# A change to a kernel

A Trainium2 kernel in Tile for eight cores. Each change is traced through the code before it is run; then its result is given, and at the end why.

## The inputs

From the reference program:

~~~python
kernel_name = 'mk_recurrent_d1_jaxref_r8_9f6400'
~~~

The reference program's inputs, by name, type and shape, before any split over the cores:

~~~text
L0_attn_x: bfloat16 [8, 256, 256]
L0_attn_w_dq: bfloat16 [192, 256]
L0_attn_w_uq: bfloat16 [256, 192]
L0_attn_w_dkv: bfloat16 [64, 256]
L0_attn_w_uk: bfloat16 [256, 64]
L0_attn_w_uv: bfloat16 [256, 64]
L0_attn_w_qr: bfloat16 [1024, 192]
L0_attn_w_kr: bfloat16 [1024, 256]
L0_attn_w_out: bfloat16 [256, 256]
L0_ffn_Wq: bfloat16 [256, 256]
L0_ffn_Wk: bfloat16 [256, 256]
L0_ffn_Wv: bfloat16 [256, 256]
L0_ffn_Wo: bfloat16 [256, 256]
L0_ffn_w_ln1: bfloat16 [256]
L0_ffn_w_ln2: bfloat16 [256]
L0_ffn_Wr: bfloat16 [8, 256]
L0_ffn_Wg: bfloat16 [8, 512, 256]
L0_ffn_Wu: bfloat16 [8, 512, 256]
L0_ffn_Wd: bfloat16 [8, 256, 512]
~~~

## The kernel

This version passes the check below.

~~~python
import ml_dtypes
import numpy as np
from concourse import mybir
import concourse.bass as bass
FP = mybir.dt.float32
BF = mybir.dt.bfloat16
AF = mybir.ActivationFunctionType
OP = mybir.AluOpType
N_WARM = 7
R_LO, R_HI = 2.0 ** -60, 2.0 ** 60
C = 112
def input_shard_spec():
    return {"L0_attn_x": (("core_a", "core_b", "hbm"), None, None)}
def _rope_tables():
    t = np.arange(256, dtype=np.float32)
    inv = (1.0 / 10000.0 ** (np.arange(0, 64, 2, dtype=np.float32) / 64)).astype(np.float32)
    f = t[:, None] * inv[None, :]
    c = np.concatenate([np.cos(f)] * 2, axis=-1)
    s = np.concatenate([-np.sin(f), np.sin(f)], axis=-1)
    tab = np.stack([c, s], axis=1)
    return np.ascontiguousarray(tab.reshape(2, 128, 2, 64).transpose(1, 0, 2, 3).reshape(128, 256)).astype(ml_dtypes.bfloat16)
def kernel(tc, ins, outs):
    nc = tc.nc
    tab_d = nc.inline_tensor(_rope_tables(), name="rope_tab")
    id_d = nc.inline_tensor(np.eye(128).astype(ml_dtypes.bfloat16), name="ident_tab")
    cst_d = nc.inline_tensor(np.concatenate([np.triu(np.ones((128, 128)), 1), np.tile(np.where(np.arange(1, 3 * C + 1) <= 256, np.arange(1, 3 * C + 1), -1), (128, 1))], 1).astype(ml_dtypes.bfloat16), name="cst_tab")
    with tc.sbuf_pool(name="w", bufs=1) as wp, tc.sbuf_pool(name="a", bufs=1) as ap, tc.psum_pool(name="ps", bufs=1) as pp:
        with tc.manual_schedule():
            _body(tc, nc, ins, outs[0], wp, ap, pp, tab_d, id_d, cst_d)
def _body(tc, nc, ins, out, wp, ap, pp, tab_d, id_d, cst_d):
    V, S, G, T, SY = nc.vector, nc.scalar, nc.gpsimd, nc.tensor, nc.sync
    def bank(name, tag="bank", bufs=6):
        return pp.tile([128, 512], FP, name=name, tag=tag, bufs=bufs)
    def bbank(name):
        return pp.tile([128, 1024], BF, name=name, tag="bank", bufs=6)
    x_sb = ap.tile([128, 2, 256], BF, name="x_sb")
    SY.dma_start(out=x_sb[:], in_=ins["L0_attn_x"][0].rearrange("(c p) e -> p c e", p=128))
    def nat(eng, name, src, c, p=128):
        t = wp.tile([p, c, src.shape[1]], BF, name=name)
        eng.dma_start(out=t[:], in_=src.rearrange("(c p) e -> p c e", p=p))
        return t
    wq_n = nat(S, "wq_n", ins["L0_ffn_Wq"], 2)
    ident = wp.tile([128, 128], BF, name="ident")
    SY.dma_start(out=ident[:], in_=id_d[:])
    wk_n = nat(SY, "wk_n", ins["L0_ffn_Wk"], 2)
    wv_n = nat(SY, "wv_n", ins["L0_ffn_Wv"], 2)
    S.preload_act_table(AF.Sqrt)
    wln = wp.tile([128, 2, 2], BF, name="wln")
    with nc.allow_non_contiguous_dma(reason="tiny"):
        G.dma_start(out=wln[:, 0, :], in_=ins["L0_ffn_w_ln1"].rearrange("(c p) -> p c", p=128))
    tab = wp.tile([128, 2, 2, 64], BF, name="tab")
    SY.dma_start(out=tab[:].rearrange("p a b c -> p (a b c)"), in_=tab_d[:])
    wd_n = wp.tile([128, 2, 256], BF, name="wd_n")
    SY.dma_start(out=wd_n[0:64, 0, :], in_=ins["L0_attn_w_dq"][0:64, :])
    SY.dma_start(out=wd_n[64:128, 0, :], in_=ins["L0_attn_w_dkv"][:, :])
    SY.dma_start(out=wd_n[:, 1, :], in_=ins["L0_attn_w_dq"][64:192, :])
    wukv_n = wp.tile([128, 2, 2, 128], BF, name="wukv_n")
    wuq_n = wp.tile([128, 2, 256], BF, name="wuq_n")
    G.memset(wukv_n[:, :, :, 0:64], 0.0)
    G.memset(wuq_n[:, :, 64:128], 0.0)
    G.dma_start(out=wukv_n[:, 0, :, 64:128], in_=ins["L0_attn_w_uk"].rearrange("(c p) e -> p c e", p=128))
    G.dma_start(out=wukv_n[:, 1, :, 64:128], in_=ins["L0_attn_w_uv"].rearrange("(c p) e -> p c e", p=128))
    G.dma_start(out=wuq_n[:, :, 0:64], in_=ins["L0_attn_w_uq"][:, 0:64].rearrange("(c p) e -> p c e", p=128))
    G.dma_start(out=wuq_n[:, :, 128:256], in_=ins["L0_attn_w_uq"][:, 64:192].rearrange("(c p) e -> p c e", p=128))
    wo_n = nat(G, "wo_n", ins["L0_ffn_Wo"], 2)
    cst = wp.tile([128, 128 + 3 * C], BF, name="cst")
    G.dma_start(out=cst[:], in_=cst_d[:])
    upper, iota = cst[:, 0:128], cst[:, 128:128 + 3 * C]
    wlnb = wp.tile([128, 256], BF, name="wlnb")
    G.dma_start(out=wlnb[:], in_=ins["L0_ffn_w_ln2"].rearrange("(a e) -> a e", a=1).to_broadcast([128, 256]))
    wr_n = wp.tile([8, 256], BF, name="wr_n")
    G.dma_start(out=wr_n[:], in_=ins["L0_ffn_Wr"][:, :])
    wout_n = nat(G, "wout_n", ins["L0_attn_w_out"], 2)
    wkrT = wp.tile([128, 2, 1024], BF, name="wkrT")
    wqrA = wp.tile([128, 1, 1024], BF, name="wqrA")
    wqrB = wp.tile([128, 1, 1024], BF, name="wqrB")
    SY.dma_start_transpose(out=wkrT[:], in_=ins["L0_attn_w_kr"][:, :])
    wgp, wup, wdp = [], [], []
    def moe_w(ep, parts="gud"):
        if "g" in parts:
            g_ = wp.tile([128, 2, 1024], BF, name=f"wg{ep}")
            SY.dma_start_transpose(out=g_[:], in_=ins["L0_ffn_Wg"][2 * ep:2 * ep + 2].rearrange("e i h -> (e i) h"))
            wgp.append(g_)
        if "u" in parts:
            u_ = wp.tile([128, 2, 1024], BF, name=f"wu{ep}")
            SY.dma_start_transpose(out=u_[:], in_=ins["L0_ffn_Wu"][2 * ep:2 * ep + 2].rearrange("e i h -> (e i) h"))
            wup.append(u_)
        if "d" in parts:
            d_ = wp.tile([128, 4, 512], BF, name=f"wd{ep}")
            SY.dma_start_transpose(out=d_[:], in_=ins["L0_ffn_Wd"][2 * ep:2 * ep + 2].rearrange("e h i -> (e h) i"))
            wdp.append(d_)
    moe_w(0)
    SY.dma_start_transpose(out=wqrA[:], in_=ins["L0_attn_w_qr"][:, 0:128])
    SY.dma_start_transpose(out=wqrB[:], in_=ins["L0_attn_w_qr"][:, 64:192])
    moe_w(1)
    wsrc = wp.tile([128, 512], BF, name="wsrc")
    V.memset(wsrc[:].bitcast(FP), 0.0)
    ones = wp.tile([128, 128], BF, name="ones")
    V.memset(ones[:], 1.0)
    nhalf = wp.tile([128, 4], FP, name="nhalf")
    V.memset(nhalf[:], -0.5)
    wqP = wp.tile([128, 2, 16, 32], BF, name="wqP")
    wkP = wp.tile([128, 2, 16, 32], BF, name="wkP")
    qtok = ap.tile([128, 2, 16, 128], BF, name="qtok")
    ktok = ap.tile([128, 2, 16, 128], BF, name="ktok")
    v2 = ap.tile([128, 2, 16, 17], BF, name="v2")
    v1 = ap.tile([128, 2, 16, 17], BF, name="v1")
    for t_ in (wqP, wkP):
        V.memset(t_[:, :, :, 16:32].bitcast(FP).rearrange("p a b c -> p (a b) c"), 0.0)
    for t_ in (v2, v1):
        V.memset(t_[:, :, :, 16:17], 1.0)
    for t_ in (ktok, qtok):
        G.memset(t_[:, :, :, 80:128].bitcast(FP).rearrange("p a b c -> p (a b) c"), 0.0)
    def warm(n, w=512):
        for _ in range(n):
            p = bank("warm")
            T.matmul(p[:, 0:w], lhsT=wsrc[:, 0:128], rhs=wsrc[:, 0:w], start=True, stop=True)
    def fill(n, w=512):
        ps = bank("fill", tag="acc", bufs=1)
        for _ in range(n):
            T.matmul(ps[:, 0:w], lhsT=wsrc[:, 0:128], rhs=wsrc[:, 0:w], start=True, stop=True, skip_group_check=True)
    warm(N_WARM)
    def cp(eng, o, i_):
        if eng is S:
            S.copy(o, i_)
        else:
            eng.tensor_copy(o, i_)
    def wtrans(dst, src, c, p, eng, name, pad=False):
        ps = bbank(name)
        m = c * p
        for kt in range(2):
            for j in range(c):
                T.transpose(ps[:, kt * m + j * p:kt * m + (j + 1) * p], src[:, j, kt * 128:(kt + 1) * 128], ident[0:p, 0:p])
        if pad:
            cp(eng, dst[:, :, :, 0:16].rearrange("p k h d -> p (k h) d"), ps[:, 0:2 * m].rearrange("p (h d) -> p h d", d=16))
        else:
            cp(eng, dst[:].rearrange("p k m -> p (k m)"), ps[:, 0:2 * m])
    st = ap.tile([128, 2, 6], FP, name="st")
    mv = ap.tile([128, 2, 2], FP, name="mv")
    for tt in range(2):
        V.bn_stats(st[:, tt, :], x_sb[:, tt, :])
    for tt in range(2):
        V.bn_aggr(mv[:, tt, :], st[:, tt, :])
    ve = ap.tile([128, 4], FP, name="ve")
    V.tensor_scalar(ve[:, 2:4], mv[:, :, 1], 1.0 + 1e-5, 1e-10, op0=OP.mult, op1=OP.add)
    V.tensor_scalar(ve[:, 0:2], mv[:, :, 1], 1e-5, None, op0=OP.add)
    rs = ap.tile([128, 4], FP, name="rs")
    S.activation(rs[:], ve[:], AF.Sqrt)
    S.preload_act_table(AF.Exp)
    V.reciprocal(rs[:], rs[:])
    rstd, rr = rs[:, 0:2], rs[:, 2:4]
    xn = ap.tile([128, 2, 256], FP, name="xn")
    xnb = ap.tile([128, 2, 256], BF, name="xnb")
    xn1 = ap.tile([128, 2, 256], BF, name="xn1")
    xnT = ap.tile([128, 2, 256], BF, name="xnT")
    xn1T = ap.tile([128, 2, 256], BF, name="xn1T")
    for tt in range(2):
        V.tensor_scalar(xn1[:, tt, :], x_sb[:, tt, :], mv[:, tt, 0:1], rr[:, tt:tt + 1], op0=OP.subtract, op1=OP.mult)
    wvT = wp.tile([128, 2, 256], BF, name="wvT")
    wtrans(wqP, wq_n, 2, 128, V, "tq", pad=True)
    wtrans(wkP, wk_n, 2, 128, V, "tk", pad=True)
    def transpose_tok(dst, src, wcol, name):
        ps = [bbank(name)]
        ps.append(bbank(name) if wcol is not None else ps[0])
        o = [0, 0 if wcol is not None else 256]
        for kt in range(2):
            for tt in range(2):
                T.transpose(ps[kt][:, o[kt] + tt * 128:o[kt] + (tt + 1) * 128], src[:, tt, kt * 128:(kt + 1) * 128], ident[:])
        if wcol is not None:
            V.tensor_scalar(dst[:, 0, :], ps[0][:, 0:256], wcol[:, 0:1], None, op0=OP.mult)
            S.activation(dst[:, 1, :], ps[1][:, 0:256], AF.Copy, scale=wcol[:, 1:2])
        else:
            V.tensor_copy(dst[:].rearrange("p a b -> p (a b)"), ps[0][:, 0:512])
    wlf = wp.tile([128, 2, 2], FP, name="wlf")
    V.tensor_copy(wlf[:, 0, :], wln[:, 0, :])
    transpose_tok(xn1T, xn1, wlf[:, 0, :], "tx1")
    qk2T = ap.tile([128, 4, 512], BF, name="qk2T")
    def qk2(b, eng):
        p = bank("qk")
        pk = bank("qk") if eng is None else p
        for (w_, o) in ((wqP, 0), (wkP, 256)):
            d_ = pk if o else p
            for kt in range(2):
                lh = w_[:, kt, 4 * b:4 * b + 4, :].rearrange("p s c -> p (s c)")
                T.matmul(d_[:, o:o + 256], lhsT=lh, rhs=xn1T[:, kt, :], start=(kt == 0 and (o == 0 or eng is None)), stop=(kt == 1), skip_group_check=True)
        if eng is None:
            S.copy(qk2T[:, b, 0:256], p[:, 0:256])
            V.tensor_copy(qk2T[:, b, 256:512], pk[:, 256:512])
        else:
            cp(eng, qk2T[:, b, :], p[:])
    def make_v(dst, lhs_fn, nk, rhs_fn, name, eng):
        p = bank(name)
        for tt in range(2):
            for kt in range(nk):
                T.matmul(p[:, tt * 256:(tt + 1) * 256], lhsT=lhs_fn(kt, tt), rhs=rhs_fn(kt), start=(kt == 0 and tt == 0), stop=(kt == nk - 1), skip_group_check=True)
        cp(eng, dst[:, :, :, 0:16].rearrange("p t h d -> p (t h) d"), p[:].rearrange("p (h d) -> p h d", d=16))
    rall = ap.tile([128, 4, 16], FP, name="rall")
    def attention(kf, qf, vt, scale, o_sb, name, tags, lag, gs):
        pts = {}
        state = {}
        def av(h):
            if h % 8 == 0:
                state["acc"] = bank(f"{name}acc", tag=tags[h // 8], bufs=1)
            acc = state["acc"]
            pT, hh = pts[h]
            c = (h % 8) * 17
            T.matmul(acc[:, c:c + 17], lhsT=pT[:, hh, 0:128], rhs=vt[:, 0, h, :], start=True, stop=True)
            T.matmul(acc[:, 136 + c:136 + c + 17], lhsT=pT[:, hh, 128:256], rhs=vt[:, 0, h, :], start=True, stop=False)
            T.matmul(acc[:, 136 + c:136 + c + 17], lhsT=pT[:, hh, 256:384], rhs=vt[:, 1, h, :], start=False, stop=True)
            if h % 8 == 7:
                g = h // 8
                a4 = acc[:, 0:272].rearrange("p (t h d) -> p t h d", t=2, d=17)
                rec = rall[:, (0 if name == "f" else 2) + g, :].rearrange("p (t h) -> p t h", t=2)
                V.reciprocal(rec, a4[:, :, :, 16])
                V.tensor_tensor(o_sb[:, :, g * 128:(g + 1) * 128].rearrange("p t (h d) -> p t h d", d=16), a4[:, :, :, 0:16],
                                rec.unsqueeze(3).to_broadcast([128, 2, 8, 16]), op=OP.mult)
        ng = 16 // gs
        def scores(g, parts=None):
            for js in (parts or (range(gs),)):
                sc = {j: bank(f"{name}sc") for j in js}
                for j in js:
                    T.matmul(sc[j][:, 0:256], lhsT=kf(gs * g + j, 0), rhs=qf(gs * g + j, 0, 256), start=True, stop=True)
                for j in js:
                    T.matmul(sc[j][:, 256:384], lhsT=kf(gs * g + j, 1), rhs=qf(gs * g + j, 128, 256), start=True, stop=True)
                for j in js:
                    if j % 2 == 0:
                        pT = ap.tile([128, 2, 384], BF, name=f"{name}pT", tag="pT", bufs=8)
                    S.activation(pT[:, j % 2, :], sc[j][:, 0:384], AF.Exp, scale=scale)
                    pts[gs * g + j] = (pT, j % 2)
                    if j % 2 == 1:
                        dg = pT[:].rearrange("p h (b q) -> p h b q", b=3)[:, :, 0:3:2, :]
                        G.affine_select(dg, dg, pattern=[[0, 2], [0, 2], [1, 128]], compare_op=OP.is_ge, fill=0.0, base=0, channel_multiplier=-1)
        def values(g):
            for j in range(gs):
                av(gs * g + j)
        def steps():
            for g in range(ng + lag):
                if g < ng:
                    scores(g)
                if g >= lag:
                    values(g - lag)
                yield
        return scores, values, steps()
    def out_proj1(o_sb, name):
        oT = ap.tile([128, 2, 2, 128], BF, name=f"{name}oT")
        for tt in range(2):
            pt = bbank(f"{name}ot")
            for kt in range(2):
                T.transpose(pt[:, kt * 128:(kt + 1) * 128], o_sb[:, tt, kt * 128:(kt + 1) * 128], ident[:])
            cp(V if name == "f" else S, oT[:, tt].rearrange("p a b -> p (a b)"), pt[:, 0:256])
        return oT
    def out_proj2(oT, wT, name):
        prs = []
        for tt in range(2):
            pr = bank(f"{name}pr")
            for kt in range(2):
                T.matmul(pr[:, 0:256], lhsT=oT[:, tt, kt, :], rhs=wT[:, kt, :], start=(kt == 0), stop=(kt == 1))
            prs.append(pr)
        return prs
    wdT = wp.tile([128, 2, 256], BF, name="wdT")
    wukvT = wp.tile([128, 2, 256], BF, name="wukvT")
    wuqT = wp.tile([128, 2, 256], BF, name="wuqT")
    woutT = wp.tile([128, 2, 256], BF, name="woutT")
    woT = wp.tile([128, 2, 256], BF, name="woT")
    cA = ap.tile([128, 256], BF, name="cA")
    cB = ap.tile([128, 256], BF, name="cB")
    qT = ap.tile([128, 16, 256], BF, name="qT")
    kT = ap.tile([128, 16, 256], BF, name="kT")
    def lat(d_, a, eng):
        p = bank("pc")
        for kt in range(2):
            T.matmul(p[:, 0:256], lhsT=wdT[:, kt, a:a + 128], rhs=xnT[:, kt, :], start=(kt == 0), stop=(kt == 1))
        cp(eng, d_[:], p[:, 0:256])
    def b_kv(eng):
        p = bbank("pwu")
        for kv in range(2):
            for c in range(2):
                T.transpose(p[:, kv * 256 + c * 128:kv * 256 + (c + 1) * 128], wukv_n[:, kv, c, :], ident[:])
        cp(eng, wukvT[:].rearrange("p a b -> p (a b)"), p[:, 0:512])
    def b_q(eng):
        p = bbank("pwq")
        for ab in range(2):
            for c in range(2):
                T.transpose(p[:, ab * 256 + c * 128:ab * 256 + (c + 1) * 128], wuq_n[:, c, ab * 128:(ab + 1) * 128], ident[:])
        cp(eng, wuqT[:].rearrange("p a b -> p (a b)"), p[:, 0:512])
    def tok_step(isq, tt):
        tok, tT = (qtok, qT) if isq else (ktok, kT)
        ts = slice(tt * 128, (tt + 1) * 128)
        raw = ap.tile([128, 16, 64], BF, name="raw", bufs=3)
        rot = ap.tile([128, 16, 64], BF, name="rot", bufs=3)
        def mm(hf):
            p = bank("pq")
            cs = slice(hf * 512, (hf + 1) * 512)
            if isq:
                T.matmul(p[:], lhsT=cA[:, ts], rhs=wqrA[:, 0, cs], start=True, stop=False)
                T.matmul(p[:], lhsT=cB[:, ts], rhs=wqrB[:, 0, cs], start=False, stop=True)
            else:
                for kt in range(2):
                    T.matmul(p[:], lhsT=xnT[:, kt, ts], rhs=wkrT[:, kt, cs], start=(kt == 0), stop=(kt == 1))
            cp(S, raw[:, hf * 8:(hf + 1) * 8, :].rearrange("p a b -> p (a b)"), p[:])
        def content(eng=V):
            p = bank("pcn")
            if isq:
                T.matmul(p[:, 0:256], lhsT=cA[:, ts], rhs=wuqT[:, 0, :], start=True, stop=False)
                T.matmul(p[:, 0:256], lhsT=cB[:, ts], rhs=wuqT[:, 1, :], start=False, stop=True)
            else:
                T.matmul(p[:, 0:256], lhsT=cA[:, ts], rhs=wukvT[:, 0, :], start=True, stop=True)
            cp(eng, tok[:, tt, :, 64:80], p[:, 0:256].rearrange("p (h d) -> p h d", d=16))
        def rotate(e0=G, e1=V):
            for hf, eng in ((0, e0), (1, e1)):
                sb = tab[:, tt, 1, hf * 32:hf * 32 + 32].unsqueeze(1).to_broadcast([128, 16, 32])
                eng.tensor_tensor(rot[:, :, hf * 32:hf * 32 + 32], raw[:, :, 32 - hf * 32:64 - hf * 32], sb, op=OP.mult)
        def cosm(eng=V):
            cosb = tab[:, tt, 0, :].unsqueeze(1).to_broadcast([128, 16, 64])
            eng.tensor_tensor(tok[:, tt, :, 0:64], raw[:], cosb, op=OP.mult)
        def late(eng=V):
            eng.tensor_tensor(tok[:, tt, :, 0:64], tok[:, tt, :, 0:64], rot[:], op=OP.add)
            SY.dma_start_transpose(out=tT[:, :, ts], in_=tok[:, tt].rearrange("p h c -> p (h c)"))
        return mm, content, rotate, cosm, late
    o2_sb = ap.tile([128, 2, 256], BF, name="o2_sb")
    o1_sb = ap.tile([128, 2, 256], BF, name="o1_sb")
    P_, A_, _ = attention(
        lambda h, kb: qk2T[32 * (h % 4):32 * (h % 4) + 16, h // 4, 256 + kb * 128:256 + (kb + 1) * 128],
        lambda h, a, b: qk2T[32 * (h % 4):32 * (h % 4) + 16, h // 4, a:b],
        v2, 0.25, o2_sb, "f", ("acc", "y"), 1, 4)
    _, _, att1 = attention(
        lambda h, kb: kT[0:80, h, kb * 128:(kb + 1) * 128],
        lambda h, a, b: qT[0:80, h, a:b],
        v1, float(1.0 / np.sqrt(80.0)), o1_sb, "m", ("acc", "acc"), 3, 2)
    def run(gen, n):
        for _ in range(n):
            next(gen, None)
    k0 = tok_step(False, 0)
    k1 = tok_step(False, 1)
    q0 = tok_step(True, 0)
    q1 = tok_step(True, 1)
    halves = (range(0, 2), range(2, 4))
    qk2(0, None)
    qk2(1, V)
    P_(0)
    qk2(2, V)
    for tt in range(2):
        V.tensor_scalar(xnb[:, tt, :], x_sb[:, tt, :], mv[:, tt, 0:1], rstd[:, tt:tt + 1], op0=OP.subtract, op1=OP.mult)
    wtrans(wvT, wv_n, 2, 128, V, "tv")
    P_(1, halves)
    transpose_tok(xnT, xnb, None, "tx")
    P_(2, halves[:1])
    qk2(3, V)
    make_v(v2, lambda kt, tt: xn1T[:, kt, tt * 128:(tt + 1) * 128], 2, lambda kt: wvT[:, kt, :], "v2p", V)
    P_(2, halves[1:])
    P_(3, halves)
    for tt in range(2):
        V.tensor_scalar(xn[:, tt, :], x_sb[:, tt, :], mv[:, tt, 0:1], rstd[:, tt:tt + 1], op0=OP.subtract, op1=OP.mult)
    A_(0)
    wtrans(wdT, wd_n, 2, 128, V, "td")
    A_(1)
    b_kv(V)
    lat(cA, 0, V)
    A_(2)
    lat(cB, 128, V)
    wtrans(woT, wo_n, 2, 128, V, "two")
    A_(3)
    G.memset(wqrA[64:128, 0, :], 0.0)
    k0[0](0)
    x2 = ap.tile([128, 2, 256], FP, name="x2")
    sq = ap.tile([128, 2, 256], BF, name="sq")
    ss = ap.tile([128, 2], FP, name="ss")
    oTf = out_proj1(o2_sb, "f")
    b_q(V)
    prs = out_proj2(oTf, woT, "f")
    k0[0](1)
    for tt in range(2):
        V.tensor_tensor(x2[:, tt, :], prs[tt][:, 0:256], xn[:, tt, :], op=OP.add)
    wrT = wp.tile([128, 2, 8], BF, name="wrT")
    S.activation(sq[:, 0, :], x2[:, 0, :], AF.Square, scale=1.0 / 16, accum_out=ss[:, 0:1])
    k1[0](0)
    k1[0](1)
    V.scalar_tensor_tensor(sq[:, 1, :], in0=x2[:, 1, :], scalar=1.0 / 256, in1=x2[:, 1, :], op0=OP.mult, op1=OP.mult, accum_out=ss[:, 1:2])
    r2 = ap.tile([128, 2], FP, name="r2")
    x2w = ap.tile([128, 2, 256], FP, name="x2w")
    G.tensor_scalar(ss[:], ss[:], 1e-5, None, op0=OP.add)
    G.tensor_tensor(r2[:], ss[:], nhalf[:, 0:2], op=OP.pow)
    V.tensor_tensor(x2w[:], x2[:], wlnb[:].unsqueeze(1).to_broadcast([128, 2, 256]), op=OP.mult)
    pw = bbank("pw")
    for kt in range(2):
        T.transpose(pw[:, kt * 8:kt * 8 + 8], wr_n[:, kt * 128:(kt + 1) * 128], ident[0:8, 0:8])
    V.tensor_copy(wrT[:].rearrange("p a b -> p (a b)"), pw[:, 0:16])
    k0[1]()
    k0[2]()
    fill(2)
    xn2 = ap.tile([128, 2, 256], BF, name="xn2")
    xn2T = ap.tile([128, 2, 256], BF, name="xn2T")
    V.tensor_scalar(xn2[:, 0, :], x2w[:, 0, :], r2[:, 0:1], None, op0=OP.mult)
    S.activation(xn2[:, 1, :], x2w[:, 1, :], AF.Copy, scale=r2[:, 1:2])
    q0[0](0)
    q0[0](1)
    k0[3]()
    transpose_tok(xn2T, xn2, None, "tx2")
    moe_w(2)
    q0[2](G, G)
    k1[1]()
    fill(2)
    def logits():
        pl = bank("pl")
        for tt in range(2):
            for kt in range(2):
                T.matmul(pl[:, tt * 8:tt * 8 + 8], lhsT=xn2T[:, kt, tt * 128:(tt + 1) * 128], rhs=wrT[:, kt, :], start=(kt == 0 and tt == 0), stop=(kt == 1), skip_group_check=True)
        return pl
    pl = logits()
    cw = ap.tile([128, 2, 8], BF, name="cw")
    posm = ap.tile([128, 2, 8], FP, name="posm")
    cnt = ap.tile([128, 8], FP, name="cnt")
    ovi = ap.tile([1, 1], mybir.dt.int32, name="ovi")
    def route_a(pl, mid=None):
        top = ap.tile([128, 2, 8], FP, name="top")
        lg = pl[:, 0:16].rearrange("p (a b) -> p a b", a=2)
        for tt in range(2):
            V.max(top[:, tt, :], lg[:, tt, :])
        mk = ap.tile([128, 2, 8], BF, name="mk")
        V.tensor_tensor(mk[:], lg, top[:, :, 1:2].to_broadcast([128, 2, 8]), op=OP.is_ge)
        df = ap.tile([128, 2, 8], FP, name="df")
        V.tensor_tensor(df[:], lg, top[:, :, 0:1].to_broadcast([128, 2, 8]), op=OP.subtract)
        ex = ap.tile([128, 2, 8], FP, name="ex")
        S.activation(ex[:], df[:], AF.Exp)
        if mid is not None:
            mid()
        po = bank("po")
        T.matmul(po[:, 0:16], lhsT=upper, rhs=mk[:].rearrange("p a b -> p (a b)"), start=True, stop=False, skip_group_check=True)
        T.matmul(po[:, 8:16], lhsT=ones[:], rhs=mk[:, 0, :], start=False, stop=True, skip_group_check=True)
        T.matmul(po[:, 16:24], lhsT=ones[:], rhs=mk[:, 0, :], start=False, stop=False, skip_group_check=True)
        T.matmul(po[:, 16:24], lhsT=ones[:], rhs=mk[:, 1, :], start=False, stop=True, skip_group_check=True)
        V.scalar_tensor_tensor(posm[:].rearrange("p a b -> p (a b)"), in0=po[:, 0:16], scalar=1.0, in1=mk[:].rearrange("p a b -> p (a b)"),
                               op0=OP.add, op1=OP.mult)
        return ex, mk, po
    def route_b(ex, mk, po):
        cu = ap.tile([128, 2, 8], FP, name="cu")
        den = ap.tile([128, 2], FP, name="den")
        for tt in range(2):
            V.scalar_tensor_tensor(cu[:, tt, :], in0=ex[:, tt, :], scalar=1.0, in1=mk[:, tt, :], op0=OP.mult, op1=OP.mult, accum_out=den[:, tt:tt + 1])
        V.reciprocal(den[:], den[:])
        V.scalar_tensor_tensor(cw[:], in0=cu[:], scalar=0.5, in1=den[:].unsqueeze(2).to_broadcast([128, 2, 8]), op0=OP.mult, op1=OP.mult)
        V.tensor_scalar(cnt[:], po[:, 16:24], float(C), None, op0=OP.is_gt)
    y_box = {}
    Ps, PT, wc, xg, ams, yEs = {}, {}, {}, {}, {}, {}
    def sel_p(e, off=0):
        Ps[e] = ap.tile([128, 2, C], BF, name="Ps", bufs=3)
        for tt in range(2):
            V.tensor_scalar(Ps[e][:, tt, :], iota[:, off:off + C], posm[:, tt, e:e + 1], None, op0=OP.is_equal)
    def gather(e, eng):
        p = bank("xgp")
        for hb in range(2):
            for tt in range(2):
                T.matmul(p[:, hb * C:(hb + 1) * C], lhsT=xn2[:, tt, hb * 128:(hb + 1) * 128], rhs=Ps[e][:, tt, :], start=(tt == 0), stop=(tt == 1))
        xg[e] = ap.tile([128, 2, C], BF, name="xg", bufs=3)
        cp(eng, xg[e][:].rearrange("p a b -> p (a b)"), p[:, 0:2 * C])
    def trans_p(e, eng):
        p = bank("pwt")
        pb = p[:].bitcast(BF)
        for tt in range(2):
            T.transpose(pb[0:C, tt * 128:(tt + 1) * 128], Ps[e][:, tt, :], ident[:])
        for tt in range(2):
            T.matmul(p[0:C, 256:257], lhsT=Ps[e][:, tt, :], rhs=cw[:, tt, e:e + 1], start=(tt == 0), stop=(tt == 1), skip_group_check=True)
        PT[e] = ap.tile([C, 2, 128], BF, name="PT", bufs=4)
        wc[e] = ap.tile([C, 1], FP, name="wc", bufs=4)
        cp(eng, PT[e][:].rearrange("p a b -> p (a b)"), pb[0:C, 0:256])
        V.tensor_copy(wc[e][:], p[0:C, 256:257])
    def hidden(e, hu_act=True, mid=None):
        def mm(w_, nm):
            p = bank(nm)
            for ib in range(4):
                i0 = (e % 2) * 512 + ib * 128
                for kt in range(2):
                    T.matmul(p[:, ib * C:(ib + 1) * C], lhsT=w_[e // 2][:, kt, i0:i0 + 128], rhs=xg[e][:, kt, :], start=(kt == 0), stop=(kt == 1))
            return p
        hg = mm(wgp, "hg")
        th = ap.tile([128, 4 * C], BF, name="th", bufs=3)
        S.activation(th[:], hg[:, 0:4 * C], AF.Tanh, scale=0.5)
        if mid is not None:
            mid()
        hu = mm(wup, "hu")
        gh = ap.tile([128, 4 * C], BF, name="gh", bufs=3)
        V.scalar_tensor_tensor(gh[:], in0=th[:], scalar=1.0, in1=hg[:, 0:4 * C], op0=OP.add, op1=OP.mult)
        am = ap.tile([128, 4 * C], BF, name="am", bufs=3)
        ams[e] = am
        if hu_act:
            hb = ap.tile([128, 4 * C], BF, name="hb", bufs=3)
            S.copy(hb[:], hu[:, 0:4 * C])
            return lambda: V.tensor_tensor(am[:], gh[:], hb[:], op=OP.mult)
        return lambda: V.tensor_tensor(am[:], gh[:], hu[:, 0:4 * C], op=OP.mult)
    def down(e, eng):
        p = bank("yE")
        for ib in range(4):
            T.matmul(p[0:C, 0:256], lhsT=ams[e][:, ib * C:(ib + 1) * C], rhs=wdp[e // 2][:, ib, (e % 2) * 256:(e % 2) * 256 + 256], start=(ib == 0), stop=(ib == 3))
        yEs[e] = ap.tile([C, 256], BF, name="yEs", bufs=3)
        if eng is S:
            S.activation(yEs[e][:], p[0:C, 0:256], AF.Copy, scale=wc[e][:])
        else:
            V.tensor_scalar(yEs[e][:], p[0:C, 0:256], wc[e][:], None, op0=OP.mult)
    def scatter(e, first=False, last=False):
        if "y" not in y_box:
            y_box["y"] = pp.tile([128, 2, 256], FP, name="y", tag="y", bufs=1)
        y = y_box["y"]
        for tt in range(2):
            T.matmul(y[:, tt, :], lhsT=PT[e][:, tt, :], rhs=yEs[e][:], start=(first and tt == 0), stop=last, skip_group_check=True)
    def plain_pass(off, first=False):
        sel_p(0, off)
        gather(0, S)
        trans_p(0, S)
        sel_p(1, off)
        for e in range(8):
            am_op = hidden(e)
            if e < 7:
                gather(e + 1, S)
                trans_p(e + 1, S)
            am_op()
            if e >= 1:
                down(e - 1, S)
                scatter(e - 1, first=first and e == 1, last=True)
            if e < 6:
                sel_p(e + 2, off)
        down(7, S)
        scatter(7, last=True)
    s_sb = ap.tile([128, 2, 256], BF, name="s_sb")
    rt = route_a(pl, lambda: k0[4]())
    q1[0](0)
    q1[0](1)
    make_v(v1, lambda kt, tt: cA[:, tt * 128:(tt + 1) * 128], 1, lambda kt: wukvT[:, 1, :], "v1p", S)
    sel_p(0)
    gather(0, S)
    q0[1](S)
    q1[1](S)
    k1[2]()
    sel_p(1)
    k1[3]()
    route_b(*rt)
    k1[4]()
    q0[3]()
    sel_p(2)
    q1[2](G, G)
    q0[4]()
    att = lambda n=1: run(att1, n)
    for e in range(8):
        am_op = hidden(e, e < 4 or e == 7, att if 5 <= e < 7 else None)
        if e < 4:
            am_op()
        if e == 0:
            trans_p(0, S)
        if e + 1 < 8:
            gather(e + 1, S if e < 4 else V)
            trans_p(e + 1, S if e < 4 else V)
        if e >= 4:
            am_op()
        if 4 <= e < 7:
            att()
        if e >= 1:
            down(e - 1, S if e < 5 or e == 7 else V)
        if e >= 2:
            scatter(e - 2, first=(e == 2))
        if 0 < e < 6:
            sel_p(e + 2)
        if e == 0:
            wtrans(woutT, wout_n, 2, 128, S, "tout")
            q1[3]()
        if e == 1:
            q1[4]()
            moe_w(3)
        if 4 <= e < 7:
            att(2)
        if e == 2:
            ovf = ap.tile([1, 1], FP, name="ovf")
            V.tensor_reduce(ovf[:], cnt[0:1, :], axis=mybir.AxisListType.X, op=OP.add)
            V.tensor_copy(ovi[:], ovf[:])
        if e == 5:
            over = nc.values_load(ovi[0:1, 0:1], min_val=0, max_val=8, skip_runtime_bounds_check_because="a count of at most 8 experts")
    every0 = ap.tile([128, 8, 258], BF, name="every0")
    every1 = ap.tile([128, 8, 256], BF, name="every1")
    res0 = ap.tile([128, 258], BF, name="res0")
    res1 = ap.tile([128, 256], BF, name="res1")
    pf_box = {}
    def range_flag():
        ok = ap.tile([128, 64], FP, name="okr")
        okc = ap.tile([128, 1], FP, name="okc")
        rf = rall[:].rearrange("p a b -> p (a b)")
        V.tensor_scalar(ok[:], rf, R_LO, None, op0=OP.is_ge)
        V.scalar_tensor_tensor(ok[:], in0=rf, scalar=R_HI, in1=ok[:], op0=OP.is_le, op1=OP.mult, accum_out=okc[:])
        badc = ap.tile([128, 1], BF, name="badc")
        V.tensor_scalar(badc[:], okc[:], -1.0, 64.0, op0=OP.mult, op1=OP.add)
        pf = bank("pf")
        T.matmul(pf[:, 0:1], lhsT=ones[:], rhs=badc[:], start=True, stop=True)
        pf_box["pf"] = pf
    def finish():
        y = y_box["y"]
        pairs = ((res0, every0), (res1, every1))
        for tt in range(2):
            o2 = ap.tile([128, 256], FP, name=f"o2{tt}")
            V.tensor_tensor(o2[:], y[:, tt, :], x2[:, tt, :], op=OP.add)
            th = ap.tile([128, 256], BF, name=f"fth{tt}")
            S.activation(th[:], o2[:], AF.Tanh, scale=0.5)
            os_ = ap.tile([128, 256], BF, name=f"os{tt}")
            V.tensor_tensor(os_[:], o2[:], s_sb[:, tt, :], op=OP.mult)
            if tt == 0 and "pf" in pf_box:
                V.tensor_copy(res0[:, 256:258], pf_box.pop("pf")[:, 0:1].to_broadcast([128, 2]))
            gs = ap.tile([128, 256], BF, name=f"gs{tt}")
            V.scalar_tensor_tensor(gs[:], in0=th[:], scalar=1.0, in1=os_[:], op0=OP.add, op1=OP.mult)
            V.tensor_tensor(pairs[tt][0][:, 0:256], gs[:], x_sb[:, tt, :], op=OP.add)
        with tc.collective(replica_groups=[list(range(8))], shared_outs=[every0[:], every1[:]], sems=2) as cc:
            for (res, every), sem in zip(pairs, cc.sems):
                cc.remote_dma_broadcast_einops(every[:], res[:], remote_sem=sem, repeat="R p f -> S p R f")
            for tt, ((res, every), sem) in enumerate(zip(pairs, cc.sems)):
                cc.wait_inc(sem, 16, acquire=[every[:]])
                SY.dma_start(out=out[:, tt * 128:(tt + 1) * 128, :].rearrange("b p e -> p b e"), in_=every[:, :, 0:256])
    oTm = out_proj1(o1_sb, "m")
    scatter(6)
    down(7, S)
    prs1 = out_proj2(oTm, woutT, "m")
    scatter(7, last=True)
    for tt in range(2):
        S.activation(s_sb[:, tt, :], prs1[tt][:, 0:256], AF.Copy, scale=0.5)
    with tc.If(over != 0, preferred_fallthrough_block=False):
        plain_pass(C)
        plain_pass(2 * C)
    range_flag()
    finish()
    anyf = ap.tile([1, 1], FP, name="anyf")
    V.tensor_reduce(anyf[:], every0[0:1, :, 256], axis=mybir.AxisListType.X, op=OP.max)
    anyi = ap.tile([1, 1], mybir.dt.int32, name="anyi")
    V.tensor_copy(anyi[:], anyf[:])
    flag = nc.values_load(anyi[0:1, 0:1], min_val=0, max_val=8192, skip_runtime_bounds_check_because="a count of at most 8192 elements")
    def safe_attention(kf, qf, vt, scale, o_sb):
        for h in range(16):
            for tt in range(2):
                nk = 128 * (tt + 1)
                sc = bank("zsc")
                T.matmul(sc[:, 0:nk], lhsT=qf(h, tt * 128, tt * 128 + 128), rhs=kf(h, nk), start=True, stop=True)
                sf = ap.tile([128, 256], FP, name="zsf", bufs=2)
                S.activation(sf[:, 0:nk], sc[:, 0:nk], AF.Copy, scale=scale)
                dg = sf[:, tt * 128:nk]
                G.affine_select(dg, dg, pattern=[[-1, 128]], compare_op=OP.is_ge, fill=-3.0e38, base=0, channel_multiplier=1)
                mx = ap.tile([128, 1], FP, name="zmx", bufs=2)
                V.tensor_reduce(mx[:], sf[:, 0:nk], axis=mybir.AxisListType.X, op=OP.max)
                V.tensor_scalar(sf[:, 0:nk], sf[:, 0:nk], mx[:], None, op0=OP.subtract)
                pb = ap.tile([128, 256], BF, name="zpb", bufs=2)
                S.activation(pb[:, 0:nk], sf[:, 0:nk], AF.Exp)
                pt = bbank("zpt")
                for kb in range(tt + 1):
                    T.transpose(pt[:, kb * 128:(kb + 1) * 128], pb[:, kb * 128:(kb + 1) * 128], ident[:])
                pts = ap.tile([128, 256], BF, name="zps", bufs=2)
                V.tensor_copy(pts[:, 0:nk], pt[:, 0:nk])
                ac = bank("zac")
                for kb in range(tt + 1):
                    T.matmul(ac[:, 0:17], lhsT=pts[:, kb * 128:(kb + 1) * 128], rhs=vt[:, kb, h, :], start=(kb == 0), stop=(kb == tt))
                rc = ap.tile([128, 1], FP, name="zrc", bufs=2)
                V.reciprocal(rc[:], ac[:, 16:17])
                V.tensor_scalar(o_sb[:, tt, h * 16:(h + 1) * 16], ac[:, 0:16], rc[:], None, op0=OP.mult)
    with tc.If(flag != 0, preferred_fallthrough_block=False):
        safe_attention(
            lambda h, n: qk2T[32 * (h % 4):32 * (h % 4) + 16, h // 4, 256:256 + n],
            lambda h, a, b: qk2T[32 * (h % 4):32 * (h % 4) + 16, h // 4, a:b], v2, 0.25, o2_sb)
        safe_attention(lambda h, n: kT[0:80, h, 0:n], lambda h, a, b: qT[0:80, h, a:b], v1, float(1.0 / np.sqrt(80.0)), o1_sb)
        prs1 = out_proj2(out_proj1(o1_sb, "m"), woutT, "m")
        for tt in range(2):
            S.activation(s_sb[:, tt, :], prs1[tt][:, 0:256], AF.Copy, scale=0.5)
        prs = out_proj2(out_proj1(o2_sb, "f"), woT, "f")
        for tt in range(2):
            V.tensor_tensor(x2[:, tt, :], prs[tt][:, 0:256], xn[:, tt, :], op=OP.add)
            V.scalar_tensor_tensor(sq[:, tt, :], in0=x2[:, tt, :], scalar=1.0 / 256, in1=x2[:, tt, :], op0=OP.mult, op1=OP.mult, accum_out=ss[:, tt:tt + 1])
        G.tensor_scalar(ss[:], ss[:], 1e-5, None, op0=OP.add)
        G.tensor_tensor(r2[:], ss[:], nhalf[:, 0:2], op=OP.pow)
        V.tensor_tensor(x2w[:], x2[:], wlnb[:].unsqueeze(1).to_broadcast([128, 2, 256]), op=OP.mult)
        for tt in range(2):
            V.tensor_scalar(xn2[:, tt, :], x2w[:, tt, :], r2[:, tt:tt + 1], None, op0=OP.mult)
        transpose_tok(xn2T, xn2, None, "tx2")
        route_b(*route_a(logits()))
        y_box.clear()
        plain_pass(0, True)
        plain_pass(C)
        plain_pass(2 * C)
        finish()
~~~

## The check

Each version is built for the chip and then run in the instruction-level simulator with its race detector on. The run must end, and the outputs must be finite and agree with the reference within bounds. A version can fail by a data race, a semaphore race, a deadlock, NaN or inf, wrong values, a read of memory that it has not written, or a refusal by the build. The simulator fills memory that was never written with NaN and refuses most reads of bytes that still belong to an earlier tile. Tile gives a tile its slot at its first write; tiles of one tag take their slots in the order in which the code first writes them, while other ready work may be reordered; a deadlock over slots is found when the kernel is built.

## Change 1, to the kernel above

~~~diff
--- before.py
+++ after.py
@@ -44,6 +44,8 @@
     SY.dma_start(out=ident[:], in_=id_d[:])
     wk_n = nat(SY, "wk_n", ins["L0_ffn_Wk"], 2)
     wv_n = nat(SY, "wv_n", ins["L0_ffn_Wv"], 2)
+    wkrT = wp.tile([128, 2, 1024], BF, name="wkrT")
+    SY.dma_start_transpose(out=wkrT[:], in_=ins["L0_attn_w_kr"][:, :])
     S.preload_act_table(AF.Sqrt)
     wln = wp.tile([128, 2, 2], BF, name="wln")
     with nc.allow_non_contiguous_dma(reason="tiny"):
@@ -71,10 +73,8 @@
     wr_n = wp.tile([8, 256], BF, name="wr_n")
     G.dma_start(out=wr_n[:], in_=ins["L0_ffn_Wr"][:, :])
     wout_n = nat(G, "wout_n", ins["L0_attn_w_out"], 2)
-    wkrT = wp.tile([128, 2, 1024], BF, name="wkrT")
     wqrA = wp.tile([128, 1, 1024], BF, name="wqrA")
     wqrB = wp.tile([128, 1, 1024], BF, name="wqrB")
-    SY.dma_start_transpose(out=wkrT[:], in_=ins["L0_attn_w_kr"][:, :])
     wgp, wup, wdp = [], [], []
     def moe_w(ep, parts="gud"):
         if "g" in parts:
@@ -396,7 +396,7 @@
     q0[0](1)
     k0[3]()
     transpose_tok(xn2T, xn2, None, "tx2")
-    moe_w(2)
+    moe_w(2, "gu")
     q0[2](G, G)
     k1[1]()
     fill(2)
@@ -563,6 +563,7 @@
             q1[3]()
         if e == 1:
             q1[4]()
+            moe_w(2, "d")
             moe_w(3)
         if 4 <= e < 7:
             att(2)
@@ -576,7 +577,6 @@
     every1 = ap.tile([128, 8, 256], BF, name="every1")
     res0 = ap.tile([128, 258], BF, name="res0")
     res1 = ap.tile([128, 256], BF, name="res1")
-    pf_box = {}
     def range_flag():
         ok = ap.tile([128, 64], FP, name="okr")
         okc = ap.tile([128, 1], FP, name="okc")
@@ -587,7 +587,7 @@
         V.tensor_scalar(badc[:], okc[:], -1.0, 64.0, op0=OP.mult, op1=OP.add)
         pf = bank("pf")
         T.matmul(pf[:, 0:1], lhsT=ones[:], rhs=badc[:], start=True, stop=True)
-        pf_box["pf"] = pf
+        V.tensor_copy(res0[:, 256:258], pf[:, 0:1].to_broadcast([128, 2]))
     def finish():
         y = y_box["y"]
         pairs = ((res0, every0), (res1, every1))
@@ -598,8 +598,6 @@
             S.activation(th[:], o2[:], AF.Tanh, scale=0.5)
             os_ = ap.tile([128, 256], BF, name=f"os{tt}")
             V.tensor_tensor(os_[:], o2[:], s_sb[:, tt, :], op=OP.mult)
-            if tt == 0 and "pf" in pf_box:
-                V.tensor_copy(res0[:, 256:258], pf_box.pop("pf")[:, 0:1].to_broadcast([128, 2]))
             gs = ap.tile([128, 256], BF, name=f"gs{tt}")
             V.scalar_tensor_tensor(gs[:], in0=th[:], scalar=1.0, in1=os_[:], op0=OP.add, op1=OP.mult)
             V.tensor_tensor(pairs[tt][0][:, 0:256], gs[:], x_sb[:, tt, :], op=OP.add)
@@ -612,6 +610,7 @@
     oTm = out_proj1(o1_sb, "m")
     scatter(6)
     down(7, S)
+    range_flag()
     prs1 = out_proj2(oTm, woutT, "m")
     scatter(7, last=True)
     for tt in range(2):
@@ -619,7 +618,6 @@
     with tc.If(over != 0, preferred_fallthrough_block=False):
         plain_pass(C)
         plain_pass(2 * C)
-    range_flag()
     finish()
     anyf = ap.tile([1, 1], FP, name="anyf")
     V.tensor_reduce(anyf[:], every0[0:1, :, 256], axis=mybir.AxisListType.X, op=OP.max)
~~~

### Trace

1. The hunks, in order.
 - Hunk 1 and 2: `wkrT` and its `SY.dma_start_transpose` move from after the `wout_n` load to just after `wv_n`, ahead of `tab` and `wd_n` on the SP queue. Same shape, pool `w`, bufs=1.
 - Hunk 3: `moe_w(2)` becomes `moe_w(2, "gu")`.
 - Hunk 4: `moe_w(2, "d")` is put after `q1[4]()` at e == 1, before `moe_w(3)`.
 - Hunks 5 to 7: `pf_box` goes. `range_flag` now copies `pf` into `res0[:, 256:258]` itself, and `finish` no longer copies.
 - Hunks 8 and 9: `range_flag()` moves from after the `tc.If(over != 0 …)` to between `down(7, S)` and `out_proj2(oTm, woutT, "m")`.

2. `wkrT` early. The writer reads only the input `L0_attn_w_kr`, and the output is a fresh bufs=1 tile. The first reader is `k0[0](0)`, far later. All transposes are issued from `SY`, so the stream stays single; the Trainium skill's corruption rule concerns transposes from different streams. Ordinary DMAs beside a transpose need nothing by the same page. Closed by `SY.dma_start_transpose(out=wkrT[:], ...)`.

3. Does `wdp` keep its indexing? `moe_w(0)` and `moe_w(1)` append two each. `moe_w(2, "gu")` appends to `wgp` and `wup` index 2. At e == 1, "d" appends `wd2` at `wdp[2]`, then `moe_w(3)` appends index 3 to all three lists. `down(4, …)` reads `wdp[2]` and is called at e = 5; `down(6)` at e = 7 reads `wdp[3]`. In the second parts call, neither "g" nor "u" is in "d", so no tile is made twice. Names `wg2`, `wu2`, `wd2` remain unique. The index order holds.

4. Is a transpose now beside remote writes? The broadcast sits in `finish`, long after `down(4)` and `down(6)` have consumed `wd2` and `wd3` on this core. Another core may send early, but the relative position of the last transposes is that of `moe_w(3)`, which already followed this point. Moving `wd2` just ahead of `moe_w(3)` adds no later transpose: the last on the queue is still `wd3`.

5. Are the `rall` inputs complete at the new position? `rall` is [128,4,16]: "f" fills rows 0 and 1, "m" rows 2 and 3, in `av` at h = 7 and 15. Steps in att1: ng = 8, lag = 3, so 11 steps are needed. Calls in the loop: e = 4 gives att() and att(2), 3. e = 5 gives mid 1, then 1, then 2, 4. e = 6 gives 4. The total is 11. The last `values(7)` runs at e == 6, before `range_flag`. All 64 columns are written.

6. Does `pf` get a bank in time? Tag "bank" has 6 slots, tags "acc" and "y" one each, which makes 8 banks. New order of first writes: two `mot` banks, `yE` of `down(7)`, `pf`, two `mpr`. Each has a reader: `pf` by the `tensor_copy` inside `range_flag`, `mpr` by the `S.activation` copies. In V's queue, `range_flag`'s ops wait only on `rall` and the matmul `pf`; T's `pf` matmul waits on `badc`, written earlier on V. The reader of `pf` is placed before any later allocation needing its slot. No cycle. `warm` default tag is "bank" too, so no extra bank.

7. Does the `If` body lose anything? `plain_pass` takes "bank" slots; `pf` is released before it, where formerly `pf` lived after it. It does not touch `res0` or `rall`. `pf`, `ok`, `okc`, `badc` tiles are not used there.

8. `res0[:, 256:258]`: the writer is now before the `If`, and `res0` gets its slot at that first write, bufs=1. `finish` writes `0:256`; the broadcast `cc.remote_dma_broadcast_einops(every[:], res[:], ...)` reads all 258. In the second `finish` inside `If(flag != 0)`, columns 256:258 still hold the first value, just as when the box had been popped. Is `res0` defined before `range_flag()` is called? `res0 = ap.tile(...)` precedes the def. Yes.

9. Operand rules. The copy reads PSUM [128,1] broadcast to 2 in fp32 on V and writes bf16 SBUF: unchanged from the old form. `pf` matmul has bf16 operands, start=True, in its own bank. The accumulation group in `y` is open, with `scatter(6)` before and `scatter(7, last=True)` after; `pf` is a different bank, so its `first_mm` clears nothing in `y`.

10. `finish`'s references to `pf_box` are both gone, and no line elsewhere names it. The name `th` there is untouched.

11. Values: range test constants and the sum are unchanged; `okc` over 64 columns, `pf` summed across 128 partitions. The flag is the same number.

12. Weighing: no fault has been found. The riskiest new access is the early write to `res0[:, 256:258]` from `pf`, closed by the eleven att1 steps that fill `rall` and by the copy sitting directly behind its matmul. The remaining doubt is the slot order of `pf` among in-order queues. The forecast is a pass.

Verdict before the run: it passes the check (chance of passing: 90 in 100).

### Result

The version passed the check.

## Why change 1 passed

A near version deadlocked:

~~~text
concourse.bass_interp.DeadlockException: Deadlock detected!
Tile xgp_1243 (needed by I-1239, BassTileConditionalBlock from kernel.py::621) is waiting for a slot of tag 'bank' of pool 'ps' (bufs=6); only 1 of that tag's slots is held (by pf_1233), but this control-flow block can't start until as many are free as its body uses.
If the tiles on a line above must be live at the same time, raise bufs= for their tag or give some of them another tag.
Core 0, ins I-2105, InstTensorTensor from kernel.py::597 deadlocked waiting for instruction I-2102, InstMatmult from kernel.py::504 to complete in instruction I-2105
[cut]
~~~

From that version to this one (the hunks that bear on the fault; 5 others are left out):

~~~diff
--- before.py
+++ after.py
@@ -589,5 +588,5 @@
         pf = bank("pf")
         T.matmul(pf[:, 0:1], lhsT=ones[:], rhs=badc[:], start=True, stop=True)
-        pf_box["pf"] = pf
+        V.tensor_copy(res0[:, 256:258], pf[:, 0:1].to_broadcast([128, 2]))
     def finish():
         y = y_box["y"]
@@ -600,6 +599,4 @@
             os_ = ap.tile([128, 256], BF, name=f"os{tt}")
             V.tensor_tensor(os_[:], o2[:], s_sb[:, tt, :], op=OP.mult)
-            if tt == 0 and "pf" in pf_box:
-                V.tensor_copy(res0[:, 256:258], pf_box.pop("pf")[:, 0:1].to_broadcast([128, 2]))
             gs = ap.tile([128, 256], BF, name=f"gs{tt}")
             V.scalar_tensor_tensor(gs[:], in0=th[:], scalar=1.0, in1=os_[:], op0=OP.add, op1=OP.mult)
~~~

The risk is the lifetime of `pf` across `with tc.If(over != 0 …)`. The tag `bank` has 6 slots, and `plain_pass` writes many tiles of it in the block (`xgp`, `pwt`, `hg`, `hu`, `yE`). The message gives the rule: the block "can't start until as many are free as its body uses". It names `xgp_1243` as waiting while only one slot is held, by `pf_1233`.

In the near version `range_flag()` already stood before the `If`, but it only stored `pf_box["pf"] = pf`. The one reader of `pf` was `V.tensor_copy(res0[:, 256:258], pf_box.pop("pf")…)` in `finish`, which is called after the `If`. The block needed the slot of `pf`, and that slot could be freed only by code after the block.

The passing version reads `pf` in `range_flag` itself: `V.tensor_copy(res0[:, 256:258], pf[:, 0:1].to_broadcast([128, 2]))`. The slot is therefore released before the `If`. The two `mpr` tiles are likewise read by the `S.activation` copies into `s_sb` ahead of it.

The original kernel kept the late reader safely, because its `range_flag()` was called after the `If`. The early copy also has complete input: the eleven `att1` steps end at e == 6, so `rall` is filled.

The trace in hindsight. The forecast was right. Step 7 decided it: "`pf` is released before it, where formerly `pf` lived after it". Step 5's count recounts correctly: 3 + 4 + 4 = 11, and ng + lag = 8 + 3. 

The trace never stated the rule as the message puts it for tag `bank`: this control-flow block can't start until as many of that tag's slots are free as its body uses. Step 6 treated only the order of queues and slots, and step 12 left "the slot order of `pf` among in-order queues" as its doubt. The pass settles that doubt for the build and simulator. Step 4 compares the position of the last transpose with `moe_w(3)`. The simulator pass does not settle transposes beside remote writes on a chip, which is not run there.

To carry over. When a PSUM tile is first written before a `tc.If` whose body uses the same tag, check that its last reader also stands before the `If`; a reader after it can hold a slot the block needs in order to start.
